# A change to a kernel

A Trainium2 kernel in raw Bass. Each change is traced through the code before it is run; then its result is given, and at the end why.

## The inputs

From the reference program:

~~~python
kernel_name = 'mk_adj_resnorm_d4_adj_r2_c8d3b8'
~~~

The reference program's inputs, by name, type and shape:

~~~text
x: float32 [8192, 64]
adj: float32 [8192, 8192]
L0_gnn_W: float32 [64, 64]
L1_gnn_t: float32 [1]
L2_gnn_W_weight: float32 [64, 64]
L2_gnn_W_bias: float32 [64]
L3_gnn_W_gat: float32 [64, 64]
L3_gnn_a_gat: float32 [128, 1]
L3_gnn_w_ih_e: float32 [192, 128]
L3_gnn_w_hh_e: float32 [192, 64]
L3_gnn_b_ih_e: float32 [192]
L3_gnn_b_hh_e: float32 [192]
L3_gnn_w_ih_n: float32 [192, 64]
L3_gnn_w_hh_n: float32 [192, 64]
L3_gnn_b_ih_n: float32 [192]
L3_gnn_b_hh_n: float32 [192]
~~~

## The kernel

This version passes the check below. Parts that the changes do not touch are left out, as marked.

~~~python
from contextlib import ExitStack
import concourse.bass as bass
from concourse import mybir
F32 = mybir.dt.float32
BF16 = mybir.dt.bfloat16
F16 = mybir.dt.float16
I32 = mybir.dt.int32
ALU = mybir.AluOpType
ACT = mybir.ActivationFunctionType
AX = mybir.AxisListType
P = 128
N = 8192
D = 64
ROWS = 8
SB = N // ROWS
Q = 4
KK = SB // P // Q
G = SB // P
TILES = N // P
HALF = 512
H_SCALE = 4096.0
L_SCALE = 2048.0
CQ = 32
LN_EPS = 1e-5
NORM_EPS = 1e-7
NEG_INF = -9000000000000000.0
SLOPE = 0.2
class RingSems:
    pass
def build(nc, adj, x_in, w0, w2t, b2, wg, wgt, a_gat, wihe, whhe, bihe, bhhe, wihn, whhn, bihn, bhhn, out):
    ctx = ExitStack()
    with ctx:
        def sb(name, shape, dt=F32):
            return ctx.enter_context(nc.sbuf_tensor(name, shape, dt))
        def pb(name, shape):
            return ctx.enter_context(nc.psum_tensor(name, shape, F32))
        def sem(name):
            return ctx.enter_context(nc.semaphore(name))
        X = sb("X", [P, TILES, 2 * D])
        H = sb("H", [P, TILES, 2 * D], F16)
# ... lines 41 to 46 left out
        ring = sb("ring", [P, Q, KK, SB])
        signs = sb("signs", [P, Q, KK, SB], F16)
        xs = sb("xs", [P, Q, KK, 2 * D])
        hs = sb("hs", [P, Q, KK, 2 * D], F16)
        sums_sb = sb("sums_sb", [P, SB])
        aux_sb = sb("aux_sb", [P, SB])
# ... lines 53 to 65 left out
        ones = sb("ones", [P, CQ])
        both = {s: sb(f"both{s}", [P, P]) for s in (2, 3, 4)}
# ... lines 68 to 73 left out
        fold = {1: fold_w0[:, :], 2: fold_w0[:, :], 3: fold_id[:, :], 4: fold_w2[:, :], 5: fold_wg[:, :]}
        b2_sb = sb("b2_sb", [P, D])
        wgt_sb = sb("wgt_sb", [D, D])
        a_sb = sb("a_sb", [D, 2])
        score_w = sb("score_w", [P, 2])
        w_edge = sb("w_edge", [P, 4 * D])
        w_rest = sb("w_rest", [P, 8 * D])
        gate_b16 = sb("gate_b16", [2 * CQ + 2, 8 * D], BF16)
        ones16 = sb("ones16", [P, P], BF16)
        ones_h = sb("ones_h", [P, CQ], F16)
        sums = pb("sums", [P, SB])
        sign_sums = pb("sign_sums", [P, SB])
        counts = pb("counts", [P, SB])
        turn = pb("turn", [P, SB])
        turned = turn[:, :].rearrange("p (g c) -> p g c", g=G)
        sign_turned = counts[:, :].rearrange("p (g c) -> p g c", g=G)
        DEG, CNT = D, D + 1
        S = sb("S", [P, G, 2 * D])
        ST = sb("ST", [P, G, P])
        ET = sb("ET", [P, G, P])
        rz = sb("rz", [P, G, 2, 2 * D])
        EH = S
        cand = sb("cand", [P, G, 2, 2 * D])
        RP = z[:, :, :]
        early = S[:, :, :].rearrange("p g c -> p (g c)")
        gate_b = early[0:2 * CQ + 2, 0:8 * D]
        gate_b_rest = early[0:2 * CQ + 2, 8 * D:16 * D]
        bias16 = ST[0:2 * CQ + 2, 0:2, :].rearrange("p g c -> p (g c)").bitcast(BF16)
# ... lines 102 to 126 left out
        loaded, used, masked, signs_used = main.loaded, main.used, main.masked, main.signs_used
        staged, h_staged = main.staged, main.h_staged
        act_copied, dve_copied, t_ready, t_free, s_ready, s_free = (
            main.act_copied, main.dve_copied, main.t_ready, main.t_free, main.s_ready, main.s_free)
        x_loaded = sem("x_loaded")
        weights_loaded = sem("weights_loaded")
        zeroed = sem("zeroed")
        ident_made = sem("ident_made")
        rhs_made = sem("rhs_made")
        scanned = sem("scanned")
        diag_ready = sem("diag_ready")
        x_done = sem("x_done")
# ... lines 139 to 141 left out
        neg_total = sem("neg_total")
        flag_ready = sem("flag_ready")
        score_made = sem("score_made")
        score_copied = sem("score_copied")
        s_built = sem("s_built")
        st_made = sem("st_made")
        st_copied = sem("st_copied")
# ... lines 149 to 163 left out
        PAIRS = ROWS * (ROWS - 1) // 2
        TRI = PAIRS + ROWS
        ALL = ROWS * ROWS
        SEEN0 = {2: ALL, 3: ALL + TRI, 4: ALL + 2 * TRI, 5: ALL + 3 * TRI}
        UNSTAGED = ALL - PAIRS
        T0 = {2: ROWS, 3: 2 * ROWS, 4: 3 * ROWS, 5: 4 * ROWS}
        ACT0 = {1: 0, 2: ROWS - 1, 3: 2 * (ROWS - 1), 4: 3 * (ROWS - 1), 5: 4 * (ROWS - 1)}
        DVE0 = {2: ROWS, 3: 2 * ROWS, 4: 3 * ROWS}
        DIAG0 = {2: 0, 4: Q * ROWS, 5: 2 * Q * ROWS}
        SCAN0 = {2: 0, 3: PAIRS}
        SIGN0 = {4: ALL, 5: ALL + PAIRS}
        SROW0 = {4: 0, 5: ROWS - 1}
        LAYERS = {2: (0, 1), 3: (1, 0), 4: (0, 1)}
        def offs_before(r):
            return r * (r - 1) // 2
        def all_before(r):
            return r * (r + 1) // 2
        def seen1(r, k):
            return r * (ROWS - 1) + k
        def row_of(s, r):
            return (ROWS - 1) - r if s in (2, 4) else r
        def grid(row, col):
            return (row * ROWS + col) * Q
        def for_rows(e, body, alone=2, last_alone=False):
            for r in range(alone):
                body(r)
            with e.Fori(alone, ROWS - last_alone) as r:
                body(r)
            if last_alone:
                body(ROWS - 1)
        def for_offs(e, r, body):
            if isinstance(r, int) and r == 0:
                return
            body(0)
            if not (isinstance(r, int) and r == 1):
                with e.Fori(1, r) as j:
                    body(j)
        def settle(e):
            e.sem_inc(passed[e], 1)
        def tiles(row):
            return bass.ds(row * G, G)
        block = ctx.enter_context(nc.Block())
        @block.sync
        def _(sp):
            sp.dma_start(X[:, :, D:2 * D], x_in.rearrange("p (t c) -> p t c", t=TILES)).then_inc(x_loaded, 16)
            def load(place, q, loaded=main.loaded):
                sp.dma_start(ring[:, q, :, :],
                             adj[bass.ds(place + q, 1)].rearrange("o p (k i) -> p (o k) i", k=KK)).then_inc(loaded[q], 16)
            def wait(semaphore, n):
                sp.wait_ge(semaphore, n)
                settle(sp)
            def row1(r):
                def one(n, k):
                    for q in range(Q):
                        wait(used, n * Q + q + 1)
                        wait(masked, n * Q + q + 1)
                        load(grid(r, k), q)
                with sp.Fori(r, ROWS) as k:
                    one(seen1(r, k), k)
                for_offs(sp, r, lambda j: one(seen1(r, ROWS + j), j))
            for_rows(sp, row1)
            sp.wait_ge(masked, ALL * Q + Q)
            def row(s, r):
                before = SEEN0[s] + all_before(r)
                here = row_of(s, r)
                act_done, act_before = {
                    2: (scanned, offs_before(r)), 3: (scanned, SCAN0[3] + all_before(r)),
                    4: (masked, SIGN0[4] + offs_before(r)), 5: (masked, SIGN0[5] + all_before(r))}[s]
                def one(n, place):
                    for q in range(Q):
                        wait(used, (before + n) * Q + q + 1)
                        wait(act_done, (act_before + n) * Q + q + 1)
                        load(place, q)
                for_offs(sp, r, lambda j: one(j, grid(here, row_of(s, j))))
                one(r, grid(here, here))
            for s in (2, 3, 4):
                for_rows(sp, lambda r: row(s, r))
                if s == 3:
                    sp.wait_ge(scanned, ALL * Q + Q)
            sp.wait_ge(flag_ready, 1)
            flag = sp.value_load(any_neg[0:1, 0:1], min_val=0, max_val=1)
            with sp.If(flag > 0):
                sp.wait_ge(used, SEEN0[5] * Q + Q)
                sp.wait_ge(masked, SIGN0[5] * Q + Q)
                with sp.Fori(0, ROWS) as m:
                    with sp.Fori(0, ROWS) as j:
                        for q in range(Q):
                            wait(extra.used, (m * ROWS + j) * Q + q + 1)
                            wait(extra.masked, (m * ROWS + j) * Q + q + 1)
                            load(grid(m, (m + j) % ROWS), q, extra.loaded)
                sp.wait_ge(extra.used, ALL * Q + Q)
                sp.wait_ge(extra.masked, ALL * Q + Q)
            for_rows(sp, lambda r: row(5, r))
            with sp.Fori(0, ROWS) as f:
                wait(y_ready, f + 1)
                sp.dma_start(out.rearrange("p (t c) -> p t c", t=TILES)[:, tiles(f), :],
                             X[:, tiles(f), 0:D]).then_inc(stored, 16)
            sp.wait_ge(stored, 16 * ROWS)
        @block.gpsimd
        def _(pool):
# ... lines 264 to 308 left out
            assert len(loads) == WEIGHT_LOADS
            def stage(seen, q, row, lo, hi_, k=main):
                pool.wait_ge(k.used, seen * Q + q + 1)
                settle(pool)
                nc.gpsimd.tensor_copy(xs[:, q, :, lo:hi_],
                                      X[:, bass.ds(row * G + q * KK, KK), lo:hi_]).then_inc(k.staged, 1)
            def stage_h(seen, q, row, k=main):
                pool.wait_ge(k.signs_used, seen * Q + q + 1)
                settle(pool)
                nc.gpsimd.tensor_copy(hs[:, q, :, :], H[:, bass.ds(row * G + q * KK, KK), :]).then_inc(k.h_staged, 1)
            def row1(r):
                def off(j):
                    pool.wait_ge(x_done, j + 1)
                    settle(pool)
                    for q in range(Q):
                        stage(seen1(r, ROWS + j), q, j, 0, D)
                for_offs(pool, r, off)
            for_rows(pool, row1)
            def row(s, r):
                before = SEEN0[s] + all_before(r)
                here = row_of(s, r)
                a = LAYERS[s][0]
                def off(j):
                    pool.wait_ge(x_done, ROWS * (s - 1) + j + 1)
                    settle(pool)
                    for q in range(Q):
                        stage(before + j, q, row_of(s, j), 0, 2 * D)
                    if s == 4:
                        for q in range(Q):
                            stage_h(SIGN0[4] + offs_before(r) + j, q, row_of(s, j))
                for_offs(pool, r, off)
                pool.wait_ge(x_done, ROWS * (s - 1))
                for q in range(Q):
                    stage(before + r, q, here, a * D, (a + 1) * D)
            for s in (2, 3, 4):
                for_rows(pool, lambda r: row(s, r))
            pool.wait_ge(x_done, ROWS * 4)
            def one(seen, signs_seen, row, k=main):
                for q in range(Q):
                    stage(seen, q, row, D, 2 * D, k)
                for q in range(Q):
                    stage_h(signs_seen, q, row, k)
            pool.wait_ge(flag_ready, 1)
            flag = pool.value_load(any_neg[0:1, 0:1], min_val=0, max_val=1)
            with pool.If(flag > 0):
                pool.wait_ge(used, SEEN0[5] * Q + Q)
                pool.wait_ge(signs_used, SIGN0[5] * Q + Q)
                with pool.Fori(0, ROWS) as m:
                    with pool.Fori(0, ROWS) as j:
                        one(m * ROWS + j, m * ROWS + j, (m + j) % ROWS, extra)
                pool.wait_ge(extra.used, ALL * Q + Q)
                pool.wait_ge(extra.signs_used, ALL * Q + Q)
            def row5(r):
                n = all_before(r)
                for_offs(pool, r, lambda j: one(SEEN0[5] + n + j, SIGN0[5] + n + j, j))
                one(SEEN0[5] + n + r, SIGN0[5] + n + r, r)
            for_rows(pool, row5)
        @block.tensor
        def _(pe):
            for free in (used, signs_used):
                pe.sem_inc(free, Q)
            pe.wait_ge(weights_loaded, 16 * WEIGHT_LOADS)
            pe.wait_ge(rhs_made, 2)
            for half in range(2):
                for c in range(2):
                    last = nc.tensor.matmul(turn[half * D:half * D + D, c:c + 1], wgt_sb[:, :],
                                            a_sb[:, (half + c) % 2:(half + c) % 2 + 1], start=True, stop=True)
            last.then_inc(score_made, 1)
            pe.wait_ge(score_copied, 1)
            def arrived(seen_loads, q):
                pe.wait_ge(loaded[q], (seen_loads + 1) * 16)
            def alone(c, q, into, first):
                for h in range(2):
                    for kk in range(KK):
                        last = nc.tensor.matmul(into[kk * D:kk * D + D, h * HALF:h * HALF + HALF],
                                                xs[:, q, kk, c * D:c * D + D],
                                                ring[:, q, kk, h * HALF:h * HALF + HALF],
                                                start=first and q == 0, stop=False, skip_group_check=True)
                return last
            def paired(q, first):
                for kk in range(KK):
                    for h in range(2):
                        last = nc.tensor.matmul(sums[:, h * HALF:h * HALF + HALF], xs[:, q, kk, :],
                                                ring[:, q, kk, h * HALF:h * HALF + HALF],
                                                start=first and q == 0 and kk == 0, stop=False, skip_group_check=True)
                return last
            def sum_over_k(into, one, block_, q, first):
                for half in range(2):
                    for kk in range(KK):
                        c = (2 * half + kk) * CQ
                        last = nc.tensor.matmul(into[c:c + CQ, :], one[:, :],
                                                block_[:, q, kk, half * HALF:half * HALF + HALF],
                                                start=first and q == 0, stop=False, skip_group_check=True,
                                                tile_position=(0, c))
                return last
            def turn_sums(into, src, place):
                for g in range(G):
                    half, t = g // (G // 2), g % (G // 2)
                    last = nc.tensor.matmul(into[:, g, place:place + 1], src[:, t * P:t * P + P],
                                            fold_count[:, half:half + 1], start=True, stop=True)
                return last
            def signs_times_h(signs_seen, first, k=main):
                h_seen = signs_seen if k is extra else signs_seen - SIGN0[4]
                for q in range(Q):
                    pe.wait_ge(k.masked, (signs_seen + 1) * Q + q + 1)
                    pe.wait_ge(k.h_staged, h_seen * Q + q + 1)
                    for kk in range(KK):
                        for h in range(2):
                            cols = slice(h * HALF, h * HALF + HALF)
                            last = nc.tensor.matmul(sign_sums[:, cols], hs[:, q, kk, :], signs[:, q, kk, cols],
                                                    start=first and q == 0 and kk == 0, stop=False, skip_group_check=True)
                    if k is extra:
                        last = sum_over_k(counts[:, 0:HALF], ones_h, signs, q, first)
                    last.then_inc(k.signs_used, 1)
            def turn_rows(pairs, into):
                for g in range(G):
                    for n, (src, rhs) in enumerate(pairs):
                        last = nc.tensor.matmul(into[:, g, 0:rhs.shape[1]], src[:, g * P:g * P + P], rhs,
                                                start=n == 0, stop=n == len(pairs) - 1)
                return last
            def turn_signs():
                for g in range(G):
                    last = nc.tensor.matmul(sign_turned[:, g, 0:D], sign_sb[:, g * P:g * P + P], fold_h[:, :],
                                            start=True, stop=True)
                return last
            def row1(r):
                def one(n, first, layer=None):
                    for q in range(Q):
                        arrived(n, q)
                        if layer is not None:
                            pe.wait_ge(staged, layer * Q + q + 1)
                            alone(0, q, sums, first == "layer")
                        sum_over_k(sign_sums[:, 0:HALF], ones, ring, q, first is True).then_inc(used, 1)
                        pe.wait_ge(masked, (n + 1) * Q + q + 1)
                        sum_over_k(sign_sums[:, HALF:SB], ones_h, signs, q, first is True).then_inc(signs_used, 1)
                one(seen1(r, r), True)
                if not (isinstance(r, int) and r == ROWS - 1):
                    with pe.Fori(r + 1, ROWS) as k:
                        one(seen1(r, k), False)
                for_offs(pe, r, lambda j: one(seen1(r, ROWS + j), "layer" if isinstance(j, int) else False,
                                              offs_before(r) + j))
                if not (isinstance(r, int) and r == 0):
                    pe.wait_ge(act_copied, r)
                    pe.wait_ge(t_free, r)
                    turn_rows([(sums_sb, fold[1])], turned)
                pe.wait_ge(dve_copied, r + 1)
                turn_sums(turned, sign_sb[:, 0:HALF], DEG)
                turn_sums(turned, sign_sb[:, HALF:SB], CNT).then_inc(t_ready, 1)
            for_rows(pe, row1, last_alone=True)
            def row(s, r):
                before = SEEN0[s] + all_before(r)
                first_row = isinstance(r, int) and r == 0
                def off(j):
                    for q in range(Q):
                        pe.wait_ge(staged, (before - UNSTAGED + j) * Q + q + 1)
                        arrived(before + j, q)
                        paired(q, isinstance(j, int)).then_inc(used, 1)
                    if s == 4:
                        if isinstance(j, int) and not (isinstance(r, int) and r == 1):
                            pe.wait_ge(s_free, r - 1)
                        signs_times_h(SIGN0[4] + offs_before(r) + j, isinstance(j, int))
                for_offs(pe, r, off)
                pe.wait_ge(t_free, T0[s] + r)
                for q in range(Q):
                    pe.wait_ge(staged, (before - UNSTAGED + r) * Q + q + 1)
                    if s in DIAG0:
                        pe.wait_ge(diag_ready, DIAG0[s] + r * Q + q + 1)
                    else:
                        arrived(before + r, q)
                    alone(LAYERS[s][0], q, turn, True).then_inc(used, 1)
                pairs = [(aux_sb, fold[s])]
                pe.wait_ge(dve_copied, DVE0[s] + r + 1)
                if not first_row:
                    pe.wait_ge(act_copied, ACT0[s] + r)
                    pairs = [(sums_sb, both[s][:, :])] + pairs
                turn_rows(pairs, turned).then_inc(t_ready, 1)
                if s == 4 and not first_row:
                    pe.wait_ge(main.signs_copied, r)
                    turn_signs().then_inc(s_ready, 1)
                if s == 4 and first_row:
                    pe.wait_ge(neg_summed, 1)
                    nc.tensor.matmul(counts[0:1, 0:1], neg_sum[:, :], ones[:, 0:1], start=True, stop=True)\
                        .then_inc(neg_total, 1)
# ... lines 492 to 521 left out
            def cell_s(f):
                pe.wait_ge(s_built, f + 1)
                for g in range(G):
                    last = transpose(S, g)
                last.then_inc(st_made, 1)
# ... lines 527 to 547 left out
            def row5(r):
# ... lines 549 to 560 left out
                else:
# ... lines 562 to 575 left out
                    signs_times_h(SIGN0[5] + n + r, False)
                pe.wait_ge(act_copied, ACT0[5] + r + 1)
                turn_rows([(sums_sb, fold[5])], turned).then_inc(t_ready, 1)
                pe.wait_ge(main.signs_copied, SROW0[5] + r + 1)
                turn_signs().then_inc(s_ready, 1)
            for_rows(pe, row5)
            cell_s(ROWS - 1)
            cell_e(ROWS - 1)
            cell_h(ROWS - 1)
            cell_gates(ROWS - 1)
        @block.scalar
        def _(act):
            def root(n):
                act.wait_ge(root_asked, n)
                nc.scalar.activation(root_out[:, :], root_in[:, :], ACT.Sqrt).then_inc(root_given, 1)
            for done in (masked, scanned):
                act.sem_inc(done, Q)
            def sign_block(n, count, q, wait_diag=None):
                act.wait_ge(signs_used, n * Q + q + 1)
                if wait_diag is None:
                    act.wait_ge(loaded[q], count)
                else:
                    act.wait_ge(diag_ready, wait_diag)
                nc.scalar.activation(signs[:, q, :, :], ring[:, q, :, :], ACT.Sign).then_inc(masked, 1)
            def row1(r):
                def one(k):
                    for q in range(Q):
                        sign_block(r * ROWS + k, (r * ROWS + k + 1) * 16, q)
                with act.Fori(0, ROWS) as k:
                    one(k)
                if not (isinstance(r, int) and r == 0):
                    act.wait_ge(used, (r + 1) * ROWS * Q + Q)
                    nc.scalar.copy(sums_sb[:, :], sums[:, :]).then_inc(act_copied, 1)
                root(r + 1)
            for_rows(act, row1)
            act.wait_ge(signs_used, ALL * Q + Q)
            def scan(n, count):
                for q in range(Q):
                    act.wait_ge(loaded[q], count * 16)
                    nc.scalar.activation(unused, ring[:, q, :, :].rearrange("p k i -> p (k i)"), ACT.Relu, scale=-1.0,
                                         accum_out=neg_seen[:, bass.ds(n * Q + q, 1)]).then_inc(scanned, 1)
                    act.drain()
            def row(s, r):
                def off(j):
                    count = SEEN0[s] + all_before(r) + j + 1
                    if s == 2:
                        scan(offs_before(r) + j, count)
                    elif s == 3:
                        scan(SCAN0[3] + all_before(r) + j, count)
                    else:
                        for q in range(Q):
                            sign_block(SIGN0[4] + offs_before(r) + j, count * 16, q)
                for_offs(act, r, off)
                if s == 3:
                    off(r)
                if not (isinstance(r, int) and r == 0):
                    act.wait_ge(used, (SEEN0[s] + all_before(r) + r) * Q + Q)
                    nc.scalar.copy(sums_sb[:, :], sums[:, :]).then_inc(act_copied, 1)
                    if s == 4:
                        act.wait_ge(signs_used, (SIGN0[4] + offs_before(r) + r) * Q + Q)
                        nc.scalar.copy(sign_sb[:, :], sign_sums[:, :]).then_inc(main.signs_copied, 1)
                if s < 4:
                    root(ROWS * (s - 1) + r + 1)
                else:
                    root(ROWS * 3 + 2 * r + 1)
                    root(ROWS * 3 + 2 * r + 2)
# ... lines 642 to 680 left out
                def off(j):
                    for q in range(Q):
                        sign_block(SIGN0[5] + n + j, (SEEN0[5] + n + j + 1) * 16, q)
                def diagonal():
                    for q in range(Q):
                        sign_block(SIGN0[5] + n + r, None, q, DIAG0[5] + r * Q + q + 1)
                    copy_sums(main, (SEEN0[5] + n + r + 1) * Q + Q)
# ... lines 688 to 720 left out
        def _(dve):
            V = nc.vector
            drained = [False]
            def wait(semaphore, n):
                if not drained[0]:
                    dve.drain()
                dve.wait_ge(semaphore, n)
                drained[0] = True
            def step(do, *operands):
                if not drained[0]:
                    dve.drain()
                drained[0] = False
                return do(*operands)
            def tt(o, a, b, op):
                return step(V.tensor_tensor, o, a, b, op)
            def ts(o, a, s1, s2, op0, op1=None):
                if s2 is None:
                    return step(V.tensor_scalar, o, a, s1, None, op0)
                return step(V.tensor_scalar, o, a, s1, s2, op0, op1)
            def total(o, a):
                return step(V.tensor_reduce, o, a, AX.X, ALU.add)
            def wide(s, width=D):
                return s.unsqueeze(2).to_broadcast([P, s.shape[1], width])
# ... lines 744 to 749 left out
            def layernorm(val, spare, o, n):
# ... lines 751 to 754 left out
                total(stat[1][:, :], spare)
                ts(root_in[:, :], stat[1][:, :], 1.0 / D, LN_EPS, ALU.mult, ALU.add).then_inc(root_asked, 1)
                wait(root_given, n)
                rsqrt(stat[2][:, :], root_in[:, :], root_out[:, :], stat[3][:, :])
                return tt(o, val, wide(stat[2][:, :]), ALU.mult)
            wait(weights_loaded, 16 * WEIGHT_LOADS)
            wait(rhs_made, 2)
            rest = gate_b_rest
            step(V.tensor_copy, gate_b16[0:2, :], gate_b[0:2, :])
            ts(rest[:, :], gate_b[:, :], 1.0, None, ALU.mult)
            parts16 = bias16
            step(V.tensor_copy, parts16, rest[:, :])
            tt(rest[:, :], rest[:, :], parts16, ALU.subtract)
            step(V.tensor_copy, parts16, rest[:, :])
            step(V.tensor_copy, gate_b16[CQ:CQ + 2, :], bias16[CQ:CQ + 2, :])
            tt(rest[:, :], rest[:, :], parts16, ALU.subtract)
            step(V.tensor_copy, gate_b16[2 * CQ:2 * CQ + 2, :], rest[2 * CQ:2 * CQ + 2, :])
            step(V.memset, part[:, 0:G, :], 0.0)
            step(V.memset, sign_part[:, (ROWS - 1) * G:TILES, :], 0.0)
            wait(score_made, 1)
            step(V.tensor_copy, score_w[:, :], turn[:, 0:2]).then_inc(score_copied, 1)
            wait(x_loaded, 16)
            def row1(r):
                wait(signs_used, (r + 1) * ROWS * Q + Q)
                step(V.tensor_copy, sign_sb[:, :], sign_sums[:, :]).then_inc(dve_copied, 1)
                wait(t_ready, r + 1)
                settle(dve)
                if not (isinstance(r, int) and r == 0):
                    step(V.tensor_copy, part[:, tiles(r), :], turned[:, :, 0:D])
                step(V.tensor_copy, sign_count[:, tiles(r)].unsqueeze(2), turned[:, :, CNT:CNT + 1])
                step(V.tensor_scalar, stat[0][:, :].unsqueeze(2), turned[:, :, DEG:DEG + 1], 1.0, None,
                     ALU.add).then_inc(t_free, 1)
                ts(root_in[:, :], stat[0][:, :], 2e-35, None, ALU.max).then_inc(root_asked, 1)
                wait(root_given, r + 1)
                rsqrt(stat[1][:, :], root_in[:, :], root_out[:, :], stat[3][:, :])
                ts(stat[2][:, :], stat[0][:, :], 0.0, None, ALU.is_gt)
                tt(dinv[:, bass.ds(r * G, G)], stat[1][:, :], stat[2][:, :], ALU.mult)
                tt(X[:, tiles(r), 0:D], X[:, tiles(r), D:2 * D], wide(dinv[:, bass.ds(r * G, G)]),
                   ALU.mult).then_inc(x_done, 1)
            for_rows(dve, row1)
            def fix_diag(s, r, tile0, count):
                for q in range(Q):
                    wait(loaded[q], count * 16)
                    for kk in range(KK):
                        t = q * KK + kk
                        sub = ring[:, q, kk, t * P:t * P + P]
                        if s == 2:
                            tt(z[:, 0:2, :].rearrange("p a b -> p (a b)"), sub, ident[:, :], ALU.mult)
                            total(diag[:, bass.ds(tile0 + t, 1)], z[:, 0:2, :].rearrange("p a b -> p (a b)"))
                        if s in (2, 4):
                            last = tt(sub, sub, ident[:, :], ALU.add)
                        else:
                            last = tt(sub, sub, off_diag[:, :], ALU.mult)
                    last.then_inc(diag_ready, 1)
            def row(s, r):
                first_row = isinstance(r, int) and r == 0
                here = row_of(s, r) if first_row else dve.snap(row_of(s, r))
                count = SEEN0[s] + all_before(r) + r + 1
                if s in (2, 4):
                    fix_diag(s, r, here * G, count)
                if s == 4 and first_row:
                    wait(scanned, ALL * Q + Q)
                    total(neg_sum[:, :], neg_seen[:, :]).then_inc(neg_summed, 1)
                wait(used, (SEEN0[s] + all_before(r) + r + 1) * Q + Q)
                step(V.tensor_copy, aux_sb[:, :], turn[:, :]).then_inc(dve_copied, 1)
                wait(t_ready, T0[s] + r + 1)
                settle(dve)
                tt(v[:, :, :], turned[:, :, 0:D], part[:, tiles(here), :], ALU.add)
                if first_row:
                    step(V.memset, part[:, tiles(here), :], 0.0).then_inc(t_free, 1)
                else:
                    step(V.tensor_copy, part[:, tiles(here), :], turned[:, :, D:2 * D]).then_inc(t_free, 1)
                if s == 4 and not first_row:
                    wait(s_ready, r)
                    step(V.tensor_copy, sign_part[:, tiles(here), :], sign_turned[:, :, 0:D]).then_inc(s_free, 1)
                if s == 2:
                    tt(v[:, :, :], v[:, :, :], wide(dinv[:, bass.ds(here * G, G)]), ALU.mult)
# ... lines 832 to 974 left out
                    fix_diag(5, r, None, count)
                    last_norm(r - 2)
                end_row(r)
            for_rows(dve, row5)
            candidates(ROWS - 2)
            cells(ROWS - 2)
            softmax(ROWS - 1)
# ... lines 982 to 985 left out
WEIGHT_LOADS = 38
def kernel(**inputs):
# ... lines 988 to 1010 left out
    args = [nc.dram_tensor(f"in_{n}", arrays[n].shape, mybir.dt.from_np(arrays[n].dtype), kind="ExternalInput").ap()
            for n in order]
    args.append(nc.dram_tensor("out_y", (P, TILES * D), F32, kind="ExternalOutput").ap())
# ... lines 1014 to 1018 left out
~~~

## The check

Each version is built for the chip and then run in the instruction-level simulator with its race detector on. The run must end, and the outputs must be finite and agree with the reference within bounds. A version can fail by a data race, a semaphore race, a deadlock, NaN or inf, wrong values, a read of memory that it has not written, or a refusal by the build. The simulator fills memory that was never written with NaN and refuses most reads of bytes that still belong to an earlier tile.

## Change 1, to the kernel above

~~~diff
--- before.py
+++ after.py
@@ -128,6 +128,7 @@
         staged, h_staged = main.staged, main.h_staged
         act_copied, dve_copied, t_ready, t_free, s_ready, s_free = (
             main.act_copied, main.dve_copied, main.t_ready, main.t_free, main.s_ready, main.s_free)
+        half_copied = sem("half_copied")
         x_loaded = sem("x_loaded")
         weights_loaded = sem("weights_loaded")
         zeroed = sem("zeroed")
@@ -142,7 +143,6 @@
         neg_total = sem("neg_total")
         flag_ready = sem("flag_ready")
         score_made = sem("score_made")
-        score_copied = sem("score_copied")
         s_built = sem("s_built")
         st_made = sem("st_made")
         st_copied = sem("st_copied")
@@ -178,19 +178,15 @@
             return r * (r - 1) // 2
         def all_before(r):
             return r * (r + 1) // 2
-        def seen1(r, k):
-            return r * (ROWS - 1) + k
         def row_of(s, r):
             return (ROWS - 1) - r if s in (2, 4) else r
         def grid(row, col):
             return (row * ROWS + col) * Q
-        def for_rows(e, body, alone=2, last_alone=False):
+        def for_rows(e, body, alone=3):
             for r in range(alone):
                 body(r)
-            with e.Fori(alone, ROWS - last_alone) as r:
+            with e.Fori(alone, ROWS) as r:
                 body(r)
-            if last_alone:
-                body(ROWS - 1)
         def for_offs(e, r, body):
             if isinstance(r, int) and r == 0:
                 return
@@ -198,6 +194,35 @@
             if not (isinstance(r, int) and r == 1):
                 with e.Fori(1, r) as j:
                     body(j)
+        def for_sweep1(e, r, right, left):
+            n = r * ROWS
+            if isinstance(r, int) and r < 2:
+                right(n, r)
+                with e.Fori(1, ROWS - r) as m:
+                    right(n + m, m + r)
+                if r == 1:
+                    left(n + ROWS - 1, 0)
+                return
+            left(n, 0)
+            if not isinstance(r, int):
+                with e.Fori(1, r - 1) as j:
+                    left(n + j, j)
+            with e.Fori(r - 1, ROWS - 1) as m:
+                right(n + m, m + 1)
+            left(n + ROWS - 1, r - 1)
+        def for_step(e, r, off, diagonal):
+            if isinstance(r, int) and r == 0:
+                diagonal(0)
+            elif isinstance(r, int) and r == 1:
+                diagonal(0)
+                off(1, 0)
+            else:
+                off(0, 0)
+                if not isinstance(r, int):
+                    with e.Fori(1, r - 1) as j:
+                        off(j, j)
+                diagonal(r - 1)
+                off(r, r - 1)
         def settle(e):
             e.sem_inc(passed[e], 1)
         def tiles(row):
@@ -218,24 +243,31 @@
                         wait(used, n * Q + q + 1)
                         wait(masked, n * Q + q + 1)
                         load(grid(r, k), q)
-                with sp.Fori(r, ROWS) as k:
-                    one(seen1(r, k), k)
-                for_offs(sp, r, lambda j: one(seen1(r, ROWS + j), j))
+                for_sweep1(sp, r, one, one)
             for_rows(sp, row1)
             sp.wait_ge(masked, ALL * Q + Q)
             def row(s, r):
                 before = SEEN0[s] + all_before(r)
                 here = row_of(s, r)
-                act_done, act_before = {
-                    2: (scanned, offs_before(r)), 3: (scanned, SCAN0[3] + all_before(r)),
-                    4: (masked, SIGN0[4] + offs_before(r)), 5: (masked, SIGN0[5] + all_before(r))}[s]
-                def one(n, place):
+                def one(n, act_seen, place):
                     for q in range(Q):
                         wait(used, (before + n) * Q + q + 1)
-                        wait(act_done, (act_before + n) * Q + q + 1)
+                        wait(scanned if s in (2, 3) else masked, act_seen * Q + q + 1)
                         load(place, q)
-                for_offs(sp, r, lambda j: one(j, grid(here, row_of(s, j))))
-                one(r, grid(here, here))
+                def off(n, j):
+                    seen = {2: offs_before(r) + j, 3: SCAN0[3] + all_before(r) + n,
+                            4: SIGN0[4] + offs_before(r) + j, 5: SIGN0[5] + all_before(r) + n}[s]
+                    one(n, seen, grid(here, row_of(s, j)))
+                def diagonal(n):
+                    offs = offs_before(r) + n
+                    seen = {2: offs, 3: SCAN0[3] + all_before(r) + n,
+                            4: SIGN0[4] + offs, 5: SIGN0[5] + all_before(r) + n}[s]
+                    one(n, seen, grid(here, here))
+                if s == 5:
+                    for_offs(sp, r, lambda j: off(j, j))
+                    diagonal(r)
+                else:
+                    for_step(sp, r, off, diagonal)
             for s in (2, 3, 4):
                 for_rows(sp, lambda r: row(s, r))
                 if s == 3:
@@ -253,7 +285,7 @@
                             load(grid(m, (m + j) % ROWS), q, extra.loaded)
                 sp.wait_ge(extra.used, ALL * Q + Q)
                 sp.wait_ge(extra.masked, ALL * Q + Q)
-            for_rows(sp, lambda r: row(5, r))
+            for_rows(sp, lambda r: row(5, r), 2)
             with sp.Fori(0, ROWS) as f:
                 wait(y_ready, f + 1)
                 sp.dma_start(out.rearrange("p (t c) -> p t c", t=TILES)[:, tiles(f), :],
@@ -317,29 +349,39 @@
                 settle(pool)
                 nc.gpsimd.tensor_copy(hs[:, q, :, :], H[:, bass.ds(row * G + q * KK, KK), :]).then_inc(k.h_staged, 1)
             def row1(r):
-                def off(j):
+                def left(n, j):
                     pool.wait_ge(x_done, j + 1)
                     settle(pool)
                     for q in range(Q):
-                        stage(seen1(r, ROWS + j), q, j, 0, D)
-                for_offs(pool, r, off)
+                        stage(n, q, j, 0, D)
+                n = r * ROWS
+                if isinstance(r, int) and r < 2:
+                    if r == 1:
+                        left(n + ROWS - 1, 0)
+                    return
+                left(n, 0)
+                if not isinstance(r, int):
+                    with pool.Fori(1, r - 1) as j:
+                        left(n + j, j)
+                left(n + ROWS - 1, r - 1)
             for_rows(pool, row1)
             def row(s, r):
                 before = SEEN0[s] + all_before(r)
                 here = row_of(s, r)
                 a = LAYERS[s][0]
-                def off(j):
+                def off(n, j):
                     pool.wait_ge(x_done, ROWS * (s - 1) + j + 1)
                     settle(pool)
                     for q in range(Q):
-                        stage(before + j, q, row_of(s, j), 0, 2 * D)
+                        stage(before + n, q, row_of(s, j), 0, 2 * D)
                     if s == 4:
                         for q in range(Q):
                             stage_h(SIGN0[4] + offs_before(r) + j, q, row_of(s, j))
-                for_offs(pool, r, off)
-                pool.wait_ge(x_done, ROWS * (s - 1))
-                for q in range(Q):
-                    stage(before + r, q, here, a * D, (a + 1) * D)
+                def diagonal(n):
+                    pool.wait_ge(x_done, ROWS * (s - 1))
+                    for q in range(Q):
+                        stage(before + n, q, here, a * D, (a + 1) * D)
+                for_step(pool, r, off, diagonal)
             for s in (2, 3, 4):
                 for_rows(pool, lambda r: row(s, r))
             pool.wait_ge(x_done, ROWS * 4)
@@ -362,19 +404,12 @@
                 n = all_before(r)
                 for_offs(pool, r, lambda j: one(SEEN0[5] + n + j, SIGN0[5] + n + j, j))
                 one(SEEN0[5] + n + r, SIGN0[5] + n + r, r)
-            for_rows(pool, row5)
+            for_rows(pool, row5, 2)
         @block.tensor
         def _(pe):
             for free in (used, signs_used):
                 pe.sem_inc(free, Q)
-            pe.wait_ge(weights_loaded, 16 * WEIGHT_LOADS)
             pe.wait_ge(rhs_made, 2)
-            for half in range(2):
-                for c in range(2):
-                    last = nc.tensor.matmul(turn[half * D:half * D + D, c:c + 1], wgt_sb[:, :],
-                                            a_sb[:, (half + c) % 2:(half + c) % 2 + 1], start=True, stop=True)
-            last.then_inc(score_made, 1)
-            pe.wait_ge(score_copied, 1)
             def arrived(seen_loads, q):
                 pe.wait_ge(loaded[q], (seen_loads + 1) * 16)
             def alone(c, q, into, first):
@@ -420,8 +455,8 @@
                     if k is extra:
                         last = sum_over_k(counts[:, 0:HALF], ones_h, signs, q, first)
                     last.then_inc(k.signs_used, 1)
-            def turn_rows(pairs, into):
-                for g in range(G):
+            def turn_rows(pairs, into, node_tiles=range(G)):
+                for g in node_tiles:
                     for n, (src, rhs) in enumerate(pairs):
                         last = nc.tensor.matmul(into[:, g, 0:rhs.shape[1]], src[:, g * P:g * P + P], rhs,
                                                 start=n == 0, stop=n == len(pairs) - 1)
@@ -431,22 +466,30 @@
                     last = nc.tensor.matmul(sign_turned[:, g, 0:D], sign_sb[:, g * P:g * P + P], fold_h[:, :],
                                             start=True, stop=True)
                 return last
+            def score_weights():
+                for half in range(2):
+                    for c in range(2):
+                        last = nc.tensor.matmul(counts[half * D:half * D + D, c:c + 1], wgt_sb[:, :],
+                                                a_sb[:, (half + c) % 2:(half + c) % 2 + 1], start=True, stop=True)
+                last.then_inc(score_made, 1)
             def row1(r):
-                def one(n, first, layer=None):
+                def one(n, first, layer=None, opens=False):
                     for q in range(Q):
                         arrived(n, q)
                         if layer is not None:
                             pe.wait_ge(staged, layer * Q + q + 1)
-                            alone(0, q, sums, first == "layer")
-                        sum_over_k(sign_sums[:, 0:HALF], ones, ring, q, first is True).then_inc(used, 1)
+                            alone(0, q, sums, opens)
+                        sum_over_k(sign_sums[:, 0:HALF], ones, ring, q, first).then_inc(used, 1)
                         pe.wait_ge(masked, (n + 1) * Q + q + 1)
-                        sum_over_k(sign_sums[:, HALF:SB], ones_h, signs, q, first is True).then_inc(signs_used, 1)
-                one(seen1(r, r), True)
-                if not (isinstance(r, int) and r == ROWS - 1):
-                    with pe.Fori(r + 1, ROWS) as k:
-                        one(seen1(r, k), False)
-                for_offs(pe, r, lambda j: one(seen1(r, ROWS + j), "layer" if isinstance(j, int) else False,
-                                              offs_before(r) + j))
+                        sum_over_k(sign_sums[:, HALF:SB], ones_h, signs, q, first).then_inc(signs_used, 1)
+                early_row = isinstance(r, int) and r < 2
+                for_sweep1(pe, r,
+                           lambda n, k: one(n, isinstance(k, int)),
+                           lambda n, j: one(n, not early_row and isinstance(j, int) and j == 0,
+                                            offs_before(r) + j, isinstance(j, int) and j == 0))
+                if isinstance(r, int) and r == 0:
+                    pe.wait_ge(weights_loaded, 16 * WEIGHT_LOADS)
+                    score_weights()
                 if not (isinstance(r, int) and r == 0):
                     pe.wait_ge(act_copied, r)
                     pe.wait_ge(t_free, r)
@@ -454,34 +497,39 @@
                 pe.wait_ge(dve_copied, r + 1)
                 turn_sums(turned, sign_sb[:, 0:HALF], DEG)
                 turn_sums(turned, sign_sb[:, HALF:SB], CNT).then_inc(t_ready, 1)
-            for_rows(pe, row1, last_alone=True)
+            for_rows(pe, row1)
             def row(s, r):
                 before = SEEN0[s] + all_before(r)
                 first_row = isinstance(r, int) and r == 0
-                def off(j):
-                    for q in range(Q):
-                        pe.wait_ge(staged, (before - UNSTAGED + j) * Q + q + 1)
-                        arrived(before + j, q)
-                        paired(q, isinstance(j, int)).then_inc(used, 1)
+                def off(n, j):
+                    first = isinstance(j, int) and j == 0
+                    for q in range(Q):
+                        pe.wait_ge(staged, (before - UNSTAGED + n) * Q + q + 1)
+                        arrived(before + n, q)
+                        paired(q, first).then_inc(used, 1)
                     if s == 4:
-                        if isinstance(j, int) and not (isinstance(r, int) and r == 1):
+                        if first and not (isinstance(r, int) and r == 1):
                             pe.wait_ge(s_free, r - 1)
-                        signs_times_h(SIGN0[4] + offs_before(r) + j, isinstance(j, int))
-                for_offs(pe, r, off)
-                pe.wait_ge(t_free, T0[s] + r)
-                for q in range(Q):
-                    pe.wait_ge(staged, (before - UNSTAGED + r) * Q + q + 1)
-                    if s in DIAG0:
-                        pe.wait_ge(diag_ready, DIAG0[s] + r * Q + q + 1)
-                    else:
-                        arrived(before + r, q)
-                    alone(LAYERS[s][0], q, turn, True).then_inc(used, 1)
-                pairs = [(aux_sb, fold[s])]
+                        signs_times_h(SIGN0[4] + offs_before(r) + j, first)
+                def diagonal(n):
+                    pe.wait_ge(t_free, T0[s] + r)
+                    for q in range(Q):
+                        pe.wait_ge(staged, (before - UNSTAGED + n) * Q + q + 1)
+                        if s in DIAG0:
+                            pe.wait_ge(diag_ready, DIAG0[s] + r * Q + q + 1)
+                        else:
+                            arrived(before + n, q)
+                        alone(LAYERS[s][0], q, turn, True).then_inc(used, 1)
+                for_step(pe, r, off, diagonal)
                 pe.wait_ge(dve_copied, DVE0[s] + r + 1)
-                if not first_row:
+                if first_row:
+                    turn_rows([(aux_sb, fold[s])], turned).then_inc(t_ready, 1)
+                else:
+                    pairs = [(sums_sb, both[s][:, :]), (aux_sb, fold[s])]
                     pe.wait_ge(act_copied, ACT0[s] + r)
-                    pairs = [(sums_sb, both[s][:, :])] + pairs
-                turn_rows(pairs, turned).then_inc(t_ready, 1)
+                    turn_rows(pairs, turned, range(G // 2))
+                    pe.wait_ge(half_copied, ACT0[s] - ACT0[2] + r)
+                    turn_rows(pairs, turned, range(G // 2, G)).then_inc(t_ready, 1)
                 if s == 4 and not first_row:
                     pe.wait_ge(main.signs_copied, r)
                     turn_signs().then_inc(s_ready, 1)
@@ -578,7 +626,7 @@
                 turn_rows([(sums_sb, fold[5])], turned).then_inc(t_ready, 1)
                 pe.wait_ge(main.signs_copied, SROW0[5] + r + 1)
                 turn_signs().then_inc(s_ready, 1)
-            for_rows(pe, row5)
+            for_rows(pe, row5, 2)
             cell_s(ROWS - 1)
             cell_e(ROWS - 1)
             cell_h(ROWS - 1)
@@ -598,16 +646,20 @@
                     act.wait_ge(diag_ready, wait_diag)
                 nc.scalar.activation(signs[:, q, :, :], ring[:, q, :, :], ACT.Sign).then_inc(masked, 1)
             def row1(r):
-                def one(k):
-                    for q in range(Q):
+                def one(k, blocks=range(Q)):
+                    for q in blocks:
                         sign_block(r * ROWS + k, (r * ROWS + k + 1) * 16, q)
-                with act.Fori(0, ROWS) as k:
+                one(0, range(Q // 2))
+                if not (isinstance(r, int) and r == 0):
+                    root(r)
+                one(0, range(Q // 2, Q))
+                with act.Fori(1, ROWS) as k:
                     one(k)
                 if not (isinstance(r, int) and r == 0):
                     act.wait_ge(used, (r + 1) * ROWS * Q + Q)
                     nc.scalar.copy(sums_sb[:, :], sums[:, :]).then_inc(act_copied, 1)
-                root(r + 1)
             for_rows(act, row1)
+            root(ROWS)
             act.wait_ge(signs_used, ALL * Q + Q)
             def scan(n, count):
                 for q in range(Q):
@@ -616,21 +668,22 @@
                                          accum_out=neg_seen[:, bass.ds(n * Q + q, 1)]).then_inc(scanned, 1)
                     act.drain()
             def row(s, r):
-                def off(j):
-                    count = SEEN0[s] + all_before(r) + j + 1
+                def off(n, j):
+                    count = SEEN0[s] + all_before(r) + n + 1
                     if s == 2:
                         scan(offs_before(r) + j, count)
                     elif s == 3:
-                        scan(SCAN0[3] + all_before(r) + j, count)
+                        scan(SCAN0[3] + all_before(r) + n, count)
                     else:
                         for q in range(Q):
                             sign_block(SIGN0[4] + offs_before(r) + j, count * 16, q)
-                for_offs(act, r, off)
-                if s == 3:
-                    off(r)
+                def diagonal(n):
+                    if s == 3:
+                        scan(SCAN0[3] + all_before(r) + n, SEEN0[s] + all_before(r) + n + 1)
+                for_step(act, r, off, diagonal)
                 if not (isinstance(r, int) and r == 0):
-                    act.wait_ge(used, (SEEN0[s] + all_before(r) + r) * Q + Q)
-                    nc.scalar.copy(sums_sb[:, :], sums[:, :]).then_inc(act_copied, 1)
+                    act.wait_ge(used, (SEEN0[s] + all_before(r) + r + 1) * Q + Q)
+                    nc.scalar.copy(sums_sb[:, 0:HALF], sums[:, 0:HALF]).then_inc(act_copied, 1)
                     if s == 4:
                         act.wait_ge(signs_used, (SIGN0[4] + offs_before(r) + r) * Q + Q)
                         nc.scalar.copy(sign_sb[:, :], sign_sums[:, :]).then_inc(main.signs_copied, 1)
@@ -757,22 +810,21 @@
                 wait(root_given, n)
                 rsqrt(stat[2][:, :], root_in[:, :], root_out[:, :], stat[3][:, :])
                 return tt(o, val, wide(stat[2][:, :]), ALU.mult)
-            wait(weights_loaded, 16 * WEIGHT_LOADS)
-            wait(rhs_made, 2)
-            rest = gate_b_rest
-            step(V.tensor_copy, gate_b16[0:2, :], gate_b[0:2, :])
-            ts(rest[:, :], gate_b[:, :], 1.0, None, ALU.mult)
-            parts16 = bias16
-            step(V.tensor_copy, parts16, rest[:, :])
-            tt(rest[:, :], rest[:, :], parts16, ALU.subtract)
-            step(V.tensor_copy, parts16, rest[:, :])
-            step(V.tensor_copy, gate_b16[CQ:CQ + 2, :], bias16[CQ:CQ + 2, :])
-            tt(rest[:, :], rest[:, :], parts16, ALU.subtract)
-            step(V.tensor_copy, gate_b16[2 * CQ:2 * CQ + 2, :], rest[2 * CQ:2 * CQ + 2, :])
             step(V.memset, part[:, 0:G, :], 0.0)
             step(V.memset, sign_part[:, (ROWS - 1) * G:TILES, :], 0.0)
-            wait(score_made, 1)
-            step(V.tensor_copy, score_w[:, :], turn[:, 0:2]).then_inc(score_copied, 1)
+            def biases():
+                wait(weights_loaded, 16 * WEIGHT_LOADS)
+                rest = gate_b_rest
+                step(V.tensor_copy, gate_b16[0:2, :], gate_b[0:2, :])
+                ts(rest[:, :], gate_b[:, :], 1.0, None, ALU.mult)
+                parts16 = bias16
+                step(V.tensor_copy, parts16, rest[:, :])
+                tt(rest[:, :], rest[:, :], parts16, ALU.subtract)
+                step(V.tensor_copy, parts16, rest[:, :])
+                step(V.tensor_copy, gate_b16[CQ:CQ + 2, :], bias16[CQ:CQ + 2, :])
+                tt(rest[:, :], rest[:, :], parts16, ALU.subtract)
+                step(V.tensor_copy, gate_b16[2 * CQ:2 * CQ + 2, :], rest[2 * CQ:2 * CQ + 2, :])
+            wait(rhs_made, 2)
             wait(x_loaded, 16)
             def row1(r):
                 wait(signs_used, (r + 1) * ROWS * Q + Q)
@@ -791,6 +843,10 @@
                 tt(dinv[:, bass.ds(r * G, G)], stat[1][:, :], stat[2][:, :], ALU.mult)
                 tt(X[:, tiles(r), 0:D], X[:, tiles(r), D:2 * D], wide(dinv[:, bass.ds(r * G, G)]),
                    ALU.mult).then_inc(x_done, 1)
+                if isinstance(r, int) and r == 0:
+                    biases()
+                    wait(score_made, 1)
+                    step(V.tensor_copy, score_w[:, :], counts[:, 0:2])
             for_rows(dve, row1)
             def fix_diag(s, r, tile0, count):
                 for q in range(Q):
@@ -809,14 +865,17 @@
             def row(s, r):
                 first_row = isinstance(r, int) and r == 0
                 here = row_of(s, r) if first_row else dve.snap(row_of(s, r))
-                count = SEEN0[s] + all_before(r) + r + 1
+                diag_at = SEEN0[s] + all_before(r) + (1 if first_row else r)
                 if s in (2, 4):
-                    fix_diag(s, r, here * G, count)
+                    fix_diag(s, r, here * G, diag_at)
                 if s == 4 and first_row:
                     wait(scanned, ALL * Q + Q)
                     total(neg_sum[:, :], neg_seen[:, :]).then_inc(neg_summed, 1)
-                wait(used, (SEEN0[s] + all_before(r) + r + 1) * Q + Q)
+                wait(used, diag_at * Q + Q)
                 step(V.tensor_copy, aux_sb[:, :], turn[:, :]).then_inc(dve_copied, 1)
+                if not first_row:
+                    wait(used, (SEEN0[s] + all_before(r) + r + 1) * Q + Q)
+                    step(V.tensor_copy, sums_sb[:, HALF:SB], sums[:, HALF:SB]).then_inc(half_copied, 1)
                 wait(t_ready, T0[s] + r + 1)
                 settle(dve)
                 tt(v[:, :, :], turned[:, :, 0:D], part[:, tiles(here), :], ALU.add)
@@ -975,7 +1034,7 @@
                     fix_diag(5, r, None, count)
                     last_norm(r - 2)
                 end_row(r)
-            for_rows(dve, row5)
+            for_rows(dve, row5, 2)
             candidates(ROWS - 2)
             cells(ROWS - 2)
             softmax(ROWS - 1)
~~~

### Trace

1. The diff, hunk by hunk.
- Semaphores: `half_copied` is added and `score_copied` removed.
- Helpers: `seen1` and `last_alone` go, `for_rows` peels 3, and `for_sweep1` and `for_step` give new block orders.
- SP: sweeps 1 to 4 load ring in the new order, with new `used`/`masked`/`scanned` counts. Sweep 5 peels 2.
- Pool: the staging order of xs and hs follows.
- PE: the start-up waits and score matmuls move into row 0 and into `counts`. `turn_rows` takes a range, row1 has new start flags, and the diagonal sits before the last off block.
- ACT: `root(r)` moves into the next row of sweep 1. Scans and signs are reordered, and the sums copy in sweeps 2 to 4 is halved.
- DVE: the memsets come before any wait, `biases()` moves behind row 0, `diag_at` replaces `count`, and DVE copies the upper half of sums.

2. Does `for_sweep1` cover each row once?
- r=0: `right(0,0)`, then m=1..7 gives k=1..7.
- r=1: blocks 8..14 carry k=1..7, and `left(15,0)` ends the row.
- r=2: `left(16,0)`, m=1..6 gives right k=2..7 at 17..22, then `left(23,1)`.
- r=5: left 0 at 40, j=1..3 at 41..43, m=4..6 gives k=5..7 at 44..46, and `left(47,4)`.
- r=7: left 0, j=1..5, m=6 gives k=7 at 62, and `left(63,6)`.

Eight blocks each. SP, Pool and PE share these numbers, and ACT counts `r * ROWS + k`.

3. Are the start flags right in sweep 1?
- For sign_sums, r=0 and r=1 open on `right` with an int k. Row 1's left has `not early_row` False.
- From r=2, `left(n, 0)` opens. `right` has a loop variable, so its flag is False. The last left of r=2 has j=1, also False.
- For sums, `opens` holds only where j is the int 0: block 15 for r=1, and the first block after that.
- `alone` writes partitions 0..63 and 64..127 per kk, so each start clears its own quadrants. Every accumulation is opened exactly once.

4. Do the staging counts agree? PE waits for `offs_before(r) + j`. Pool emits one left for r=1, then j=0,1 for r=2, then 0,1,2 for r=3. The totals 1, 3, 6 match `offs_before(r+1)`, and 28 is PAIRS. Later sweeps use `before - UNSTAGED + n`; SEEN0[2]-36=28, which continues the count.

5. `for_step` by hand.
- r=0: diagonal 0.
- r=1: diagonal 0, off (1,0).
- r=2: off (0,0), diagonal 1, off (2,1).
- r=5: off 0, off 1..3, diagonal 4, off (5,4).
- r=7: off 0..5, diagonal 6, off (7,6).

The first off has int j=0 and no other has, so `paired(q, first)` opens sums once.

6. Could SP overwrite ring too early?
- In sweep 2, row 5, the off at n=5 waits for `scanned` at `offs_before(5)+4`, the scans issued before it. The diagonal at n=4 waits for the same number, since it has four offs before it.
- The off after the diagonal waits for `used` through the diagonal. PE gives that only after `diag_ready`, which follows DVE's read and write of the block.
- Sweep 3 scans the diagonal, and both sides count `SCAN0[3] + all_before(r) + n`.
- Sweep 4 uses the sweep-2 form with SIGN0[4]=64.
- Sweep 5 keeps diagonal last, in all printed users.

7. Does DVE look at the right load? The diagonal has n=r-1 for r>=1, so its loads end at `(SEEN0+all_before+r)*16`, which is `diag_at`. For r=0 it is +1. `wait(used, diag_at * Q + Q)` includes the initial Q and means that block is finished. The next load of that slot cannot issue before DVE's own `diag_ready`, so the `loaded` wait is exact.

8. Is turn safe while PE goes on? After the diagonal, PE writes sums and, in sweep 4, sign_sums. It touches turn again only after `dve_copied`. The next diagonal waits `t_free`, T0[s]+r. Both orders hold.

9. The split copy of sums. ACT reads columns 0:512 and DVE 512:1024, each one 2 KiB bank, so the two engines never share a bank.
- PE waits `act_copied`, then writes groups 0..3 from columns 0..511 into turn's first bank. It waits `half_copied` before groups 4..7.
- The counts are r, 7+r and 14+r; DVE has given seven per sweep.
- Next row's sums writes follow both waits on PE.
- Overwriting sums_sb: DVE has passed the preceding `t_ready`, and ACT waits for all r+1 blocks, which PE issues after its earlier turning matmuls. The Trainium skill says matmuls complete in program order.
- ACT's following sign_sums copy is in other banks.

10. Can the moved root deadlock? ACT row r handles block 8r, q=0,1, then waits `root_asked` r. Those two slots need only PE's previous row and SP loads. PE's turning needs `act_copied` r-1, given at the end of ACT row r-1, and `dve_copied`, whose inputs have been signed. DVE then asks and ACT answers. After row 7, `root(ROWS)` gives the eighth; sweep 2 starts at 9. No cycle.

11. Can late staging deadlock? Pool's off (r,r-1) waits `ROWS*(s-1)+r`, the finished row r-1. DVE gives it without needing anything of row r: the old order also needed it before row r's diagonal could be loaded. The diagonal at n=r-1 needs less. In sweep 4, Pool's xs then hs order matches PE's `paired` then `signs_times_h`.

12. The removed `score_copied`. Score matmuls now write `counts[:, 0:2]`, four starts over both partition halves, and DVE waits `score_made`. The next printed write of counts is in sweep 4 row 0, after `neg_summed`, which DVE increments after a drain and many steps. turn has no other early user. The reader of score_w is left out; PE has by then waited on later DVE increments, such as `t_free`.

13. Start-up waits. PE row 0 needs ones, ones_h, ring and signs before the weights, with `rhs_made` kept. `fold_count` and `fold[1]` come after `weights_loaded`. DVE's `biases()` runs after both waits, and S and ST are next used in printed lines only in later sweeps. The two memsets now precede `rhs_made` and `weights_loaded`. Whether anything shares the bytes of part or sign_part at start is left out; the printed lines show no alias. Hidden lines could also name `count` or `score_copied`; this is not guessed.

14. Weighing: the riskiest access is DVE's read of `sums[:, HALF:SB]` beside ACT. It is closed by the separate banks and `pe.wait_ge(half_copied, ACT0[s] - ACT0[2] + r)`. The remaining doubt is the early memsets, which no printed line turns into a fault. The forecast is that it passes.

Verdict before the run: it passes the check (chance of passing: 81 in 100).

### Result

The version passed the check.

## Why change 1 passed

A near version failed with a data race:

~~~text
RaceCondition: Single-core race (core 0)
READ(ones) without proper synchronization with prior op WRITE(ones) which is Pool instruction #7, but this READ is only synchronized with Pool instructions through #4.
Prior Instruction I-2284 :  PL Memset out=[dt.float32@ones_set:[[32, 128], [1, 32]]] mode=Const constant=1065353216 
Current Instruction I-4137 :  PE Matmult wait:S[loaded0]>=16 out=[dt.float32@sign_sums_set:[[1024, 32], [1, 512]]] in=[dt.float32@ring_set:[[8192, 128], [1, 512]], dt.float32@ones_set:[[32, 128], [1, 32]]] start_tensor_calc=True stop_tensor_calc=False tile_size=(128, 32) tile_position=(0, 0) 
  F
~~~

From that version to this one:

~~~diff
--- before.py
+++ after.py
@@ -410,4 +410,5 @@
             for free in (used, signs_used):
                 pe.sem_inc(free, Q)
+            pe.wait_ge(rhs_made, 2)
             def arrived(seen_loads, q):
                 pe.wait_ge(loaded[q], (seen_loads + 1) * 16)
@@ -489,5 +490,4 @@
                 if isinstance(r, int) and r == 0:
                     pe.wait_ge(weights_loaded, 16 * WEIGHT_LOADS)
-                    pe.wait_ge(rhs_made, 2)
                     score_weights()
                 if not (isinstance(r, int) and r == 0):
~~~

The start-up order on PE is the easiest place to break. The change moves `pe.wait_ge(weights_loaded, 16 * WEIGHT_LOADS)` and the score matmuls behind row 0's blocks. Those blocks already use `ones` as the stationary operand in `sum_over_k(sign_sums[:, 0:HALF], ones, ring, q, first)`. `pe.wait_ge(rhs_made, 2)` therefore has to stay ahead of row 0, and it does.

The near version puts that wait just before `score_weights()`, after the blocks. Its message names the pair: I-2284, Pool instruction #7, memset of `ones`, and I-4137, a PE matmul from `ring` and `ones` into `sign_sums` that waits on `loaded0` >= 16. PE was synchronized with Pool only through #4. The `loaded` wait orders the DMA into `ring` and says nothing of Pool's memset. The two differing hunks move only the `rhs_made` wait, and this version passes.

The rule comes from the message and the code: a read of what another engine wrote needs a wait that covers its own operand's writer. The Trainium skill adds that engines run in parallel and synchronize only through semaphores. The Pool lines that increment `rhs_made` are left out; the two runs suggest that its count covers the memset.

On a chip. No chip run of this version is shown, and a pass in the simulator leaves that open.

The trace in hindsight. The forecast was right. Step 13 decided it with "with `rhs_made` kept", but it never asked who writes `ones`.

Step 1 is false in "the start-up waits and score matmuls move into row 0": only the `weights_loaded` wait moves, while `rhs_made` stays ahead of row 0, as step 13 has it. Recounted and sound: blocks 40 to 47 for r=5, 28 = 64 - 36, the `half_copied` counts r, 7+r and 14+r, and roots 8 then 9.

Step 14 named the split copy of sums as riskiest; the near run shows the start-up read of `ones` as a real risk too. Steps 12 and 13 rested partly on left-out lines. The pass settles, for the simulator, the doubts about the early memsets and hidden uses of removed names.

To carry over. When a start-up block with its waits is moved behind the first loop row, list every operand that row reads, constants set by another engine included, and keep ahead of the row the wait that covers each writer.
